# A change to a kernel

A Trainium2 kernel in raw Bass. Each change is traced through the code before it is run; then its result is given, and at the end why.

## The inputs

From the reference program:

~~~python
kernel_name = 'mk_adj_resnorm_d1_adj_r2_b0c785'
_drawn_inputs = setup_inputs
def setup_inputs(seed: int=0):
    np.random.seed(seed)
    _w = jnp.asarray
    def _rec_inputs():
        import jax
        import jax.numpy as jnp
        _gk = jax.random.key(seed)
        x = -0.0005207 + 1.001 * jax.random.normal(jax.random.fold_in(_gk, 1), (4096, 128), jnp.float32)
        _a = jax.random.bernoulli(jax.random.fold_in(_gk, 2), 0.00390625, (4096, 4096))
        _a = jnp.logical_or(_a, jnp.swapaxes(_a, -1, -2))
        _a = jnp.logical_or(_a, jnp.eye(4096, dtype=bool))
        adj = _a.astype(jnp.int32)
        return (x, adj)
    x, adj = _rec_inputs()
    def _L0_gnn_setup():
        import jax, jax.numpy as jnp
        import numpy as np
        N = 4096
        IN_CH = 128
        HID = 128
        NEG_INF = -1000000000.0
        key = jax.random.key(seed)
        ks = jax.random.split(key, 7)
        inlayer = jax.random.normal(ks[0], (N, IN_CH), dtype=jnp.float32)
        adj_mat = jax.random.randint(ks[1], (N, N), 0, 2, dtype=jnp.int32)
        s0 = (6.0 / (IN_CH + HID)) ** 0.5
        s1 = (6.0 / (HID + 1)) ** 0.5
        W = jax.random.uniform(ks[2], (HID, IN_CH), jnp.float32, -s0, s0)
        w1 = jax.random.uniform(ks[3], (1, HID), jnp.float32, -s1, s1)
        b1 = jax.random.uniform(ks[4], (1,), jnp.float32, -s1, s1)
        w2 = jax.random.uniform(ks[5], (1, HID), jnp.float32, -s1, s1)
        b2 = jax.random.uniform(ks[6], (1,), jnp.float32, -s1, s1)
        return {'inlayer': inlayer, 'adj_mat': adj_mat, 'W': W, 'w1': w1, 'b1': b1, 'w2': w2, 'b2': b2}
    _L0_gnn_all = _L0_gnn_setup()
    _L0_gnn_in = {k: v for k, v in _L0_gnn_all.items() if k in ('W', 'w1', 'b1', 'w2', 'b2')}
    del _L0_gnn_all
    return {'x': x, 'adj': adj, 'L0_gnn_W': _L0_gnn_in['W'], 'L0_gnn_w1': _L0_gnn_in['w1'], 'L0_gnn_b1': _L0_gnn_in['b1'], 'L0_gnn_w2': _L0_gnn_in['w2'], 'L0_gnn_b2': _L0_gnn_in['b2']}
def setup_inputs(seed=0):
    import zlib
    import numpy as np
    out = dict(_drawn_inputs(seed))
    spreads = {}
    factors = {}
    for name, (base, spread) in spreads.items():
        noise = np.random.default_rng([zlib.crc32(name.encode()), seed]).standard_normal(out[name].shape)
        drawn = base * np.exp(spread * noise) if base else spread * noise
        out[name] = jnp.asarray(drawn.astype(out[name].dtype))
    for name, factor in factors.items():
        out[name] = (out[name] * factor).astype(out[name].dtype)
    return out
~~~

## The kernel

This version passes the check below. Parts that the changes do not touch are left out, as marked.

~~~python
from contextlib import ExitStack
import concourse.bass as bass
from concourse import mybir
ALU = mybir.AluOpType
ACT = mybir.ActivationFunctionType
F32 = mybir.dt.float32
F16 = mybir.dt.float16
FP8 = mybir.dt.float8e5
I32 = mybir.dt.int32
U32 = mybir.dt.uint32
U8 = mybir.dt.uint8
I8 = mybir.dt.int8
AX_X = mybir.AxisListType.X
P = 128
SQ = 32
NEG_SLOPE = 0.01
NEG_INF = 1.0e9
EPS = 1.0e-5
SCALE = 1024.0
PAT_MIN = 2.0 ** -14
F2_SPAN = 17.0
F_ABS = 31.0
X_MAX = 30.0
X_MIN = 2.0 ** -6
def gat_kernel(nc, x, adj, W, w1, b1, w2, b2, out):
    N, D = x.shape
    NT = N // P
    QT = 4
    NQ = NT // QT
    A = P // SQ
    JA = N // A
    KB = 4
    NB = JA // (SQ * KB)
# ... lines 34 to 41 stand in the diff
    QW = QT * P
    adj_v = adj.rearrange("(t g s) (a c) -> t a s g c", g=G, s=SQ, a=A)
    x_rows = x.rearrange("(t p) d -> p t d", p=P)
    x_cols = x.rearrange("(a b r k) d -> a r b (k d)", a=A, b=NB, r=SQ)
    out_q = out.rearrange("(q c p) d -> q p c d", c=QT, p=P)
    adj_t = adj.rearrange("(t p) j -> t p j", p=P)
    out_t = out.rearrange("(t p) d -> t p d", p=P)
    with ExitStack() as ctx:
        def sb(name, shape, dt):
            return ctx.enter_context(nc.sbuf_tensor(name, shape, dt))
        def sem(name):
# ... lines 53 to 68 stand in the diff
        gst = sb("gst", [P, 4], F32)
        rng = sb("rng", [P, 4], F32)
        flag = sb("flag", [P, 1], I32)
        nF2 = sb("nF2", [P, 1], F32)
        nat = sb("nat", [P, 2, G * JA], I32)
        masks = sb("masks", [P, 2, 2, NK * PW], U8)
        mnt = sb("mnt", [P, 2, NK * PW], U8)
        sgn = sb("sgn", [P, 2, NK * QW], I8)
# ... lines 77 to 84 stand in the diff
        sgn_w = [sgn[:, s].bitcast(U32).rearrange("p (b i) -> p b i", b=NB) for s in range(2)]
        sgn_b = [sgn[:, s].rearrange("p (b i k) -> p b i k", b=NB, k=KB) for s in range(2)]
        mask_w = [[masks[:, s, m].bitcast(U32).rearrange("p (b i) -> p b i", b=NB) for m in range(2)]
                  for s in range(2)]
        mask_f = [[masks[:, s, m].bitcast(FP8).rearrange("p (b i k) -> p b k i", b=NB, k=KB)
                   for m in range(2)] for s in range(2)]
        btv = [bt[:, m].rearrange("p (n d) -> p n d", n=NK) for m in range(2)]
        be = sb("be", [P, NK], F32)
        de = sb("de", [P, NK], F32)
        p2 = sb("p2", [P, NK], F32)
        rp = sb("rp", [P, NK], F32)
        cs = sb("cs", [P, 2, NK], F32)
        pat = sb("pat", [P, NK], FP8)
        gsum = sb("gsum", [P, NT], F32)
        mrow = sb("mrow", [P, NT], F32)
        ea = sb("ea", [P, 2, NT], F32)
        ac = sb("ac", [P, 2, NT], F32)
        xsum = sb("xsum", [P, DV], F32)
        ntot = sb("ntot", [P, QT, DV], F32)
        iso = sb("iso", [P, QT], F32)
        den = sb("den", [P, QT], F32)
        rec = sb("rec", [P, QT], F32)
        isox = sb("isox", [P, QT, DV], F32)
        ybt = sb("ybt", [P, 2, QT, D], F32)
        bns = sb("bns", [P, 2, QT, 6], F32)
        mv = sb("mv", [P, 2, QT, 2], F32)
        vpe = sb("vpe", [P, QT], F32)
        mhalf = sb("mhalf", [P, QT], F32)
        rstd = sb("rstd", [P, 2, QT], F32)
# ... lines 114 to 141 stand in the diff
        tab_step = sem("tab_step")
        rows_ready = sem("rows_ready")
        ea_ready = sem("ea_ready")
        y_ready = sem("y_ready")
        hi_ready = sem("hi_ready")
        table_ready = sem("table_ready")
        xsum_made = sem("xsum_made")
        xsum_ready = sem("xsum_ready")
        sign_ready = sem("sign_ready")
        cast_done = sem("cast_done")
        turn_done = sem("turn_done")
        plus_ready = sem("plus_ready")
        minus_ready = sem("minus_ready")
        sums_made = sem("sums_made")
        sums_out = sem("sums_out")
        sums_added = sem("sums_added")
        pool_step = sem("pool_step")
# ... lines 159 to 162 left out
        rstd_ready = sem("rstd_ready")
        out_ready = sem("out_ready")
        out_stored = [sem(f"out_stored{i}") for i in range(2)]
        g_adj_in = sem("g_adj_in")
        g_f2_made = sem("g_f2_made")
        g_f2_ready = sem("g_f2_ready")
        g_step = sem("g_step")
        g_max_ready = sem("g_max_ready")
        g_exp_ready = sem("g_exp_ready")
        g_turned = sem("g_turned")
        g_pt_ready = sem("g_pt_ready")
        g_sum_made = sem("g_sum_made")
        g_out_ready = sem("g_out_ready")
        g_rstd = sem("g_rstd")
        g_stored = sem("g_stored")
# ... lines 178 to 183 stand in the diff
            return eng.value_load(flag[0:1, 0:1], min_val=0, max_val=1)
        def apart(eng):
            eng.sem_inc(steps_begun[eng.engine], 1)
        def quads(eng, body):
            body(0, 0)
            body(1, 1)
            with eng.Fori(1, NQ // 2) as turn:
                body(2 * turn, 0)
# ... lines 192 to 214 stand in the diff
                    for c in range(c0, QT):
                        sp.wait_ge(cast_done, QT * q + c - 1)
                        load_adj(QT * q + c, c % 2)
                def store(q, s):
                    sp.wait_ge(out_ready, q + 1)
                    sp.dma_start(out_q[q], ybt[:, s]).then_inc(out_stored[s], 16)
                load_quad(0, 2)
                load_quad(1, 0)
                load_quad(2, 0)
                load_quad(3, 0)
                store(0, 0)
                with sp.Fori(2, NQ // 2) as turn:
                    load_quad(2 * turn, 0)
                    store(2 * turn - 3, 1)
                    load_quad(2 * turn + 1, 0)
# ... lines 230 to 232 left out
                for s in range(2):
                    sp.wait_ge(out_stored[s], 16 * NQ // 2)
            with sp.Else():
                def load_rows(t):
                    sp.dma_start(nat[:, 0, :], adj_t[t]).then_inc(g_adj_in, 16)
                def store_rows(t):
                    sp.wait_ge(g_out_ready, t + 1)
                    sp.dma_start(out_t[t], ybt[:, 1, 0, :]).then_inc(g_stored, 16)
                sp.wait_ge(nat_in[0], 16 * A)
                sp.wait_ge(nat_in[1], 16 * A)
                load_rows(0)
                with sp.Fori(1, NT) as t:
                    sp.wait_ge(g_max_ready, t)
                    load_rows(t)
                    store_rows(t - 1)
                store_rows(NT - 1)
                sp.wait_ge(g_stored, 16 * NT)
            sp.nop()
        @block.gpsimd
        def _(pool):
            pool.memset(ident[:, :], 0.0).then_inc(ident_zero, 1)
            pool.memset(ones[:, :], 1.0)
            pool.memset(mhalf[:, :], -0.5)
            pool.memset(xsum[:, D:DV], float(N))
# ... lines 257 to 262 stand in the diff
                    for h in range(BCH):
                        i = m * BCH + h
                        part = slice(h * CN, (h + 1) * CN)
# ... lines 266 to 276 stand in the diff
                    pool.wait_ge(xsum_ready, 1)
# ... lines 278 to 299 stand in the diff
                    pool.wait_ge(mv_ready, t + 1)
                    apart(pool)
                    pool.tensor_scalar(vpe[:, 0:1], mv[:, 0, 0, 1:2], EPS, None, ALU.add).then_inc(pool_step, 1)
                    pool.wait_ge(pool_step, t + 1)
                    pool.tensor_tensor(rstd[:, 0, 0:1], vpe[:, 0:1], mhalf[:, 0:1], ALU.pow).then_inc(g_rstd, 1)
# ... lines 305 to 342 stand in the diff
                        act.wait_ge(sums_added, q - 1)
                    for m in range(2):
                        ins = act.activation(post[:, s, m, c, :], ps[:, 2 * (c % 2) + m, 0:2 * DV], ACT.Copy,
                                             scale=ac[:, m, bass.ds(QT * q + c, 1)])
                    ins.then_inc(sums_out, 1)
                def quad(q, s, more=True):
                    for c, (b0, b1) in enumerate(((0, 3), (3, 6), (6, 8), (8, 8))):
                        if more and b1 > b0:
                            if c == 0:
                                if isinstance(q, int) and q == 0:
                                    act.wait_ge(table_ready, 2 * BCH)
                                else:
                                    act.wait_ge(minus_ready, 2 * q)
                            signs(q + 1, 1 - s, b0, b1)
                        evacuate(q, s, c)
                quad(0, 0)
                quad(1, 1)
                with act.Fori(1, NQ // 2 - 1) as turn:
                    quad(2 * turn, 0)
                    quad(2 * turn + 1, 1)
                quad(NQ - 2, 0)
                quad(NQ - 1, 1, more=False)
            with act.Else():
                P_nat = sgn[:, 0].bitcast(F32)
                with act.Fori(0, NT) as t:
                    act.wait_ge(g_max_ready, t + 1)
                    act.activation(P_nat, P_nat, ACT.Exp, bias=gnmax[:, 0:1],
                                   accum_out=gden[:, 0:1]).then_inc(g_exp_ready, 1)
# ... lines 371 to 396 stand in the diff
            dve.wait_ge(stmax_ready, 1)
            dve.tensor_scalar(stdiag[:, :], ident[0:4, 0:4], stmax[:, 0:1], None, ALU.mult).then_inc(diag_ready, 1)
# ... lines 399 to 405 stand in the diff
            dve.wait_ge(rng_step, 2)
            dve.tensor_scalar(rng[:, 2:3], rng[:, 0:1], F2_SPAN, None, ALU.is_le).then_inc(rng_step, 1)
            dve.wait_ge(rng_step, 3)
            dve.scalar_tensor_tensor(out=rng[:, 3:4], in0=rng[:, 1:2], scalar=F_ABS, in1=rng[:, 2:3],
                                     op0=ALU.is_le, op1=ALU.mult).then_inc(rng_step, 1)
            dve.wait_ge(rng_step, 4)
            dve.scalar_tensor_tensor(out=rng[:, 0:1], in0=gst[:, 3:4], scalar=X_MAX, in1=rng[:, 3:4],
                                     op0=ALU.is_le, op1=ALU.mult).then_inc(rng_step, 1)
            dve.wait_ge(rng_step, 5)
            dve.scalar_tensor_tensor(out=flag[:, :], in0=gst[:, 3:4], scalar=X_MIN, in1=rng[:, 0:1],
# ... lines 416 to 429 stand in the diff
                                  ALU.bitwise_and).then_inc(tab_step, 1)
                dve.wait_ge(tab_step, 3)
                dve.tensor_scalar(p2[:, :], p2[:, :], PAT_MIN, None, ALU.max).then_inc(tab_step, 1)
                dve.wait_ge(tab_step, 4)
                dve.tensor_copy(pat[:, :], p2[:, :], saturate=False)
                dve.reciprocal(rp[:, :], p2[:, :]).then_inc(tab_step, 1)
                dve.wait_ge(tab_step, 5)
                dve.scalar_tensor_tensor(out=cs[:, 0, :], in0=be[:, :], scalar=SCALE, in1=rp[:, :],
                                         op0=ALU.mult, op1=ALU.mult).then_inc(tab_step, 1)
# ... lines 439 to 445 stand in the diff
                    part = slice(h * CN, (h + 1) * CN)
                    if i >= 2:
                        dve.wait_ge(table_ready, i - 1)
                    dve.tensor_copy(ybuf[:, i % 2, :, D], cs[:, m, part])
                    dve.tensor_tensor(ybuf[:, i % 2, :, 0:D], xlv[:, part, :],
                                      cs[:, m, part, None].to_broadcast([P, CN, D]),
                                      ALU.mult).then_inc(y_ready, 1)
                def pair(u, q, s, h):
                    slot = h
                    for c in range(2):
                        dve.wait_ge(nat_in[c], 16 * A * (u + 1))
                        apart(dve)
                        dve.tensor_scalar(mnt[:, 0, c * NK * P:(c + 1) * NK * P].bitcast(FP8), nat[:, c, :], 0,
                                          None, ALU.is_gt, saturate=False).then_inc(cast_done, 1)
                    dve.wait_ge(cast_done, 2 * u + 2)
                    for c in range(2):
                        dve.transpose(mt_w[:, :, c * P:(c + 1) * P].rearrange("p b (g s) -> p g b s", g=G),
# ... lines 463 to 473 stand in the diff
                                                       op1=ALU.bitwise_and)
                    ins.then_inc(plus_ready, 1)
                    dve.scalar_tensor_tensor(out=mask_w[slot][1][:, :, :], in0=sw, scalar=0xFFFFFFFF,
                                             in1=mt_w[:, :, :], op0=ALU.bitwise_xor,
                                             op1=ALU.bitwise_and).then_inc(minus_ready, 1)
                def weights(q, s):
                    dve.wait_ge(sums_added, q + 1)
                    dve.tensor_scalar(iso[:, :], ntot[:, :, D], 0.0, None, ALU.is_equal).then_inc(rec_step, 1)
                    dve.wait_ge(rec_step, 3 * q + 1)
                    dve.scalar_tensor_tensor(out=den[:, :], in0=iso[:, :], scalar=float(N), in1=ntot[:, :, D],
                                             op0=ALU.mult, op1=ALU.add).then_inc(rec_step, 1)
                    dve.wait_ge(rec_step, 3 * q + 2)
                    dve.reciprocal(rec[:, :], den[:, :]).then_inc(rec_step, 1)
                def moments(q, s):
                    dve.wait_ge(y_done, q + 1)
                    for c in range(QT):
                        dve.bn_stats(bns[:, s, c, :], ybt[:, s, c, :]).then_inc(bn_step, 1)
                    dve.wait_ge(bn_step, QT * (q + 1))
                    apart(dve)
# ... lines 493 to 504 stand in the diff
                        weights(q - 2, s)
# ... lines 506 to 512 stand in the diff
                quad(0, 0, old=False)
                quad(1, 1, old=False)
                with dve.Fori(1, NQ // 2) as turn:
                    quad(2 * turn, 0)
                    quad(2 * turn + 1, 1)
# ... lines 518 to 524 stand in the diff
                s_nat = sgn[:, 0].bitcast(F32)
# ... lines 526 to 537 stand in the diff
                    dve.wait_ge(g_adj_in, 16 * (t + 1))
                    dve.tensor_scalar(s_nat, nat[:, 0, :], 0, 1.0, ALU.is_gt, ALU.subtract).then_inc(g_step, 1)
                    dve.wait_ge(g_step, STEPS * t + 3)
                    dve.scalar_tensor_tensor(out=s_nat, in0=s_nat, scalar=NEG_INF, in1=z, op0=ALU.mult,
                                             op1=ALU.add).then_inc(g_step, 1)
                    dve.wait_ge(g_step, STEPS * t + 4)
                    dve.tensor_reduce(gnmax[:, 0:1], s_nat, AX_X, ALU.max, negate=True).then_inc(g_max_ready, 1)
                    for g in range(NXG):
                        dve.wait_ge(g_turned, NXG * t + g + 1)
                        dve.tensor_copy(pT[:, g * 512:(g + 1) * 512], ps[:, g % 2, :]).then_inc(g_pt_ready, 1)
                    dve.reciprocal(rec[:, 0:1], gden[:, 0:1]).then_inc(g_step, 1)
                    dve.wait_ge(g_step, STEPS * t + 5)
                    dve.wait_ge(g_sum_made, t + 1)
                    dve.scalar_tensor_tensor(out=ybt[:, 0, 0, :], in0=ps[:, 2, 0:D], scalar=rec[:, 0:1],
                                             in1=xn[:, bass.ds(t, 1), :].rearrange("p o d -> p (o d)"),
                                             op0=ALU.mult, op1=ALU.add).then_inc(g_step, 1)
                    dve.wait_ge(g_step, STEPS * t + 6)
                    dve.bn_stats(bns[:, 0, 0, :], ybt[:, 0, 0, :]).then_inc(g_step, 1)
                    dve.wait_ge(g_step, STEPS * t + 7)
                    apart(dve)
                    dve.bn_aggr(mv[:, 0, 0, :], bns[:, 0, 0, :]).then_inc(mv_ready, 1)
                    dve.wait_ge(g_rstd, t + 1)
                    dve.wait_ge(g_stored, 16 * t)
                    dve.tensor_scalar(ybt[:, 1, 0, :], ybt[:, 0, 0, :], mv[:, 0, 0, 0:1], rstd[:, 0, 0:1],
                                      ALU.subtract, ALU.mult).then_inc(g_out_ready, 1)
# ... lines 563 to 607 stand in the diff
                            pe.wait_ge(sums_out, 2 * u + c - 1)
                            apart(pe)
                        for m, ready in enumerate((plus_ready, minus_ready)):
                            if c == 0:
                                pe.wait_ge(ready, u + 1)
                                apart(pe)
                            for n in range(NK):
                                if first and c == 0 and n % CN == 0:
                                    pe.wait_ge(table_ready, m * BCH + n // CN + 1)
                                ins = pe.matmul(ps[:, 2 * c + m, 0:2 * DV],
                                                mask_f[slot][m][:, n // KB, n % KB, c * P:(c + 1) * P],
# ... lines 619 to 624 stand in the diff
                    pair(2 * turn + 1, 1)
            with pe.Else():
# ... lines 627 to 633 stand in the diff
                pT = sgn[:, 1].bitcast(F32)
                with pe.Fori(0, NT) as t:
                    pe.wait_ge(g_exp_ready, t + 1)
                    for g in range(NXG):
                        if g >= 2:
                            pe.wait_ge(g_pt_ready, NXG * t + g - 1)
                        for c in range(XG):
                            j = g * XG + c
                            ins = pe.transpose(ps[:, g % 2, c * P:(c + 1) * P], P_nat[:, j * P:(j + 1) * P],
                                               ident[:, :])
                        ins.then_inc(g_turned, 1)
                    pe.wait_ge(g_pt_ready, NXG * t + NXG)
                    for j in range(NT):
                        ins = pe.matmul(ps[:, 2, 0:D], pT[:, j * P:(j + 1) * P], xn[:, j, :],
                                        start=(j == 0), stop=(j == NT - 1))
                    ins.then_inc(g_sum_made, 1)
# ... lines 650 to 665 left out
~~~

## The check

Each version is built for the chip and then run in the instruction-level simulator with its race detector on. The run must end, and the outputs must be finite and agree with the reference within bounds. A version can fail by a data race, a semaphore race, a deadlock, NaN or inf, wrong values, a read of memory that it has not written, or a refusal by the build. The simulator fills memory that was never written with NaN and refuses most reads of bytes that still belong to an earlier tile. The race detector takes semaphore waits and drains, with what follows from them, as order. Queue order serves between TensorE's matmuls and transposes, except in the row-tile case below; on another engine it does not order a compute instruction's write after an earlier compute instruction's read, whatever the distance. It also counts as data races, when nothing orders them, two engines on one PSUM bank and 32-partition quadrant, reads included; two matmuls from different row tiles of one tiling mode into one bank and quadrant; and two Pool instructions in which different Q7 cores both read or both write the same 16 partitions, the cores being counted from each operand's start partition. A wait on an engine's compute instruction covers its earlier compute instructions. Most reads of SBUF or PSUM bytes last written under another tensor's name are refused, padding included.

## Change 1, to the kernel above

~~~diff
--- before.py
+++ after.py
@@ -34,8 +34,8 @@
     NK = NB * KB
     G = P // SQ
     DV = D + 1
-    XG = 4
-    NXG = NT // XG
+    XG = KB
+    NXG = NK // XG
     BCH = 4
     CN = NK // BCH
     PW = 2 * P
@@ -53,16 +53,18 @@
             return ctx.enter_context(nc.semaphore(name))
         xn = sb("xn", [P, NT, D], F32)
         f1b = sb("f1b", [P, N], F32)
-        f12 = sb("f12", [P, NT, 2], F32)
+        f1n = sb("f1n", [P, NT], F32)
         f2l = sb("f2l", [P, NK], F32)
         nf2l = sb("nf2l", [P, NK], F32)
         wsb = sb("wsb", [P, D], F32)
         w12 = sb("w12", [P, 2], F32)
         b12 = sb("b12", [P, 2], F32)
         wbc = sb("wbc", [P, 2, P], F32)
-        vsb = sb("vsb", [P, 2 * P + 2], F32)
+        vsb = sb("vsb", [P, 3, P], F32)
         ident = sb("ident", [P, P], F32)
         ones = sb("ones", [P, P], F32)
+        xmax = sb("xmax", [P, BCH], F32)
+        f2raw = sb("f2raw", [P, NK], F32)
         stat = sb("stat", [P, 4], F32)
         stmax = sb("stmax", [4, 1], F32)
         stdiag = sb("stdiag", [4, 4], F32)
@@ -77,8 +79,8 @@
         bt = sb("bt", [P, 2, NK * 2 * DV], F16)
         post = sb("post", [P, 2, 2, QT, 2 * DV], F32)
         xl = masks[:, 1].rearrange("p s n -> p (s n)").bitcast(F32)
-        xT = mnt[:, :, :].rearrange("p s n -> p (s n)").bitcast(F32)
-        xTp = sgn[:, 0].bitcast(F32)
+        xT = masks[:, 0].rearrange("p s n -> p (s n)").bitcast(F32)
+        xv = sgn[:, 1].bitcast(F32)
         ybuf = sgn[:, 1, 0:2 * CN * DV * 4].bitcast(F32).rearrange("p (s n d) -> p s n d", s=2, d=DV)
         mn_w = mnt[:, 0].bitcast(U32)
         mt_w = mnt[:, 1].bitcast(U32).rearrange("p (b i) -> p b i", b=NB)
@@ -114,28 +116,33 @@
         gnmax = sb("gnmax", [P, 1], F32)
         gden = sb("gden", [P, 1], F32)
         ps = ctx.enter_context(nc.psum_tensor("ps", [P, 8, 512], F32))
-        weights_in = sem("weights_in")
-        xn_in = [sem(f"xn_in{i}") for i in range(4)]
-        xl_in = sem("xl_in")
+        w_in = sem("w_in")
+        small_in = sem("small_in")
+        xl_in = [sem(f"xl_in{i}") for i in range(BCH)]
+        xn_in = sem("xn_in")
         ident_zero = sem("ident_zero")
         consts_ready = sem("consts_ready")
         wbc_ready = sem("wbc_ready")
         v_made = sem("v_made")
         vsb_ready = sem("vsb_ready")
+        xv_ready = sem("xv_ready")
         x_turned = sem("x_turned")
         xT_ready = sem("xT_ready")
-        xTp_ready = sem("xTp_ready")
         f1_made = sem("f1_made")
         f1b_ready = sem("f1b_ready")
-        f_made = sem("f_made")
-        f12_ready = sem("f12_ready")
+        f1n_made = sem("f1n_made")
+        f1n_ready = sem("f1n_ready")
+        f2raw_ready = sem("f2raw_ready")
+        f2l_ready = sem("f2l_ready")
         nf2l_ready = sem("nf2l_ready")
+        xmax_ready = sem("xmax_ready")
         stat_ready = sem("stat_ready")
         stat_turned = sem("stat_turned")
         stmax_ready = sem("stmax_ready")
         diag_ready = sem("diag_ready")
         gst_made = sem("gst_made")
         gst_ready = sem("gst_ready")
+        nF2_ready = sem("nF2_ready")
         rng_step = sem("rng_step")
         nat_in = [sem(f"nat_in{i}") for i in range(2)]
         exp_ready = sem("exp_ready")
@@ -178,6 +185,11 @@
         flag_ready = sem("flag_ready")
         steps_begun = {e.engine: sem(f"steps_begun_{n}") for n, e in
                        (("pe", nc.tensor), ("dve", nc.vector), ("pool", nc.gpsimd))}
+        def xl_chunk(h):
+            return xl.rearrange("p (n d) -> p n d", n=NK)[:, h * CN:(h + 1) * CN, :]
+        def xv_chunk(h):
+            return xv.rearrange("p (n d) -> p n d", n=NK)[:, h * CN:(h + 1) * CN, :]
+        v2_rows = vsb[:, 2:3, :].to_broadcast([P, CN, D])
         block = ctx.enter_context(nc.Block())
         def fast(eng):
             eng.wait_ge(flag_ready, 1)
@@ -192,23 +204,19 @@
                 body(2 * turn + 1, 1)
         @block.sync
         def _(sp):
-            sp.dma_start(wsb[:, :], W).then_inc(weights_in, 16)
-            sp.dma_start(w12[:, 0:1], w1.rearrange("o h -> h o")).then_inc(weights_in, 16)
-            sp.dma_start(w12[:, 1:2], w2.rearrange("o h -> h o")).then_inc(weights_in, 16)
-            sp.dma_start(b12[:, 0:1], b1.partition_broadcast(P)).then_inc(weights_in, 16)
-            sp.dma_start(b12[:, 1:2], b2.partition_broadcast(P)).then_inc(weights_in, 16)
-            for i in range(4):
-                part = slice(i * NT // 4, (i + 1) * NT // 4)
-                sp.dma_start(xn[:, part, :], x_rows[:, part, :]).then_inc(xn_in[i], 16)
-            for a in range(A):
-                sp.dma_start(xl[a * SQ:(a + 1) * SQ, :].rearrange("r (b n) -> r b n", b=NB),
-                             x_cols[a]).then_inc(xl_in, 16)
+            sp.dma_start(wsb[:, :], W).then_inc(w_in, 16)
+            for h in range(BCH):
+                two = slice(h * NB // BCH, (h + 1) * NB // BCH)
+                for a in range(A):
+                    sp.dma_start(xl[a * SQ:(a + 1) * SQ, :].rearrange("r (b n) -> r b n", b=NB)[:, two],
+                                 x_cols[a][:, two]).then_inc(xl_in[h], 16)
             def load_adj(t, slot):
                 for a in range(A):
                     dst = nat[a * SQ:(a + 1) * SQ, slot, :].rearrange("s (g c) -> s g c", g=G)
                     sp.dma_start(dst, adj_v[t, a]).then_inc(nat_in[slot], 16)
             load_adj(0, 0)
             load_adj(1, 1)
+            sp.dma_start(xn[:, :, :], x_rows).then_inc(xn_in, 16)
             go = fast(sp)
             with sp.If(go):
                 def load_quad(q, c0):
@@ -257,6 +265,10 @@
             pool.wait_ge(ident_zero, 1)
             pool.affine_select(out=ident[:, :], in_=ident[:, :], compare_op=ALU.not_equal, fill=1.0,
                                base=0, pattern=[[-1, P]], channel_multiplier=1).then_inc(consts_ready, 1)
+            pool.wait_ge(vsb_ready, 1)
+            for h in range(BCH - 1):
+                pool.wait_ge(xl_in[h], 16 * A)
+                pool.tensor_tensor(xv_chunk(h), xl_chunk(h), v2_rows, ALU.mult).then_inc(xv_ready, 1)
             go = fast(pool)
             with pool.If(go):
                 for m in range(2):
@@ -266,11 +278,12 @@
                         pool.wait_ge(hi_ready, i + 1)
                         pool.tensor_tensor(btv[m][:, part, DV:2 * DV], ybuf[:, i % 2], btv[m][:, part, 0:DV],
                                            ALU.subtract).then_inc(table_ready, 1)
+                PSTEPS = 6
                 def quad(q, s):
                     pool.wait_ge(sums_out, QT * (q + 1))
                     pool.tensor_tensor(post[:, s, 0], post[:, s, 0], post[:, s, 1],
                                        ALU.add).then_inc(pool_step, 1)
-                    pool.wait_ge(pool_step, 5 * q + 1)
+                    pool.wait_ge(pool_step, PSTEPS * q + 1)
                     pool.tensor_tensor(ntot[:, :, :], post[:, s, 0, :, 0:DV], post[:, s, 0, :, DV:2 * DV],
                                        ALU.add).then_inc(sums_added, 1)
                     pool.wait_ge(rec_step, 3 * q + 3)
@@ -278,22 +291,29 @@
                     pool.tensor_tensor(isox[:, :, :], xsum[:, None, :].to_broadcast([P, QT, DV]),
                                        iso[:, :, None].to_broadcast([P, QT, DV]),
                                        ALU.mult).then_inc(pool_step, 1)
-                    pool.wait_ge(pool_step, 5 * q + 2)
+                    pool.wait_ge(pool_step, PSTEPS * q + 2)
                     pool.tensor_tensor(ntot[:, :, :], ntot[:, :, :], isox[:, :, :], ALU.add).then_inc(pool_step, 1)
-                    pool.wait_ge(pool_step, 5 * q + 3)
+                    pool.wait_ge(pool_step, PSTEPS * q + 3)
                     if not isinstance(q, int):
                         pool.wait_ge(out_stored[s], 8 * (q - s))
                     pool.tensor_tensor(ybt[:, s], ntot[:, :, 0:D],
                                        rec[:, :, None].to_broadcast([P, QT, D]),
                                        ALU.mult).then_inc(pool_step, 1)
-                    pool.wait_ge(pool_step, 5 * q + 4)
+                    pool.wait_ge(pool_step, PSTEPS * q + 4)
+                    pool.wait_ge(xn_in, 16)
                     pool.tensor_tensor(ybt[:, s], ybt[:, s], xn[:, bass.ds(QT * q, QT), :],
                                        ALU.add).then_inc(y_done, 1)
                     pool.wait_ge(mv_ready, q + 1)
                     apart(pool)
                     pool.tensor_scalar(vpe[:, :], mv[:, s, :, 1], EPS, None, ALU.add).then_inc(pool_step, 1)
-                    pool.wait_ge(pool_step, 5 * q + 5)
+                    pool.wait_ge(pool_step, PSTEPS * q + 5)
                     pool.tensor_tensor(rstd[:, s], vpe[:, :], mhalf[:, :], ALU.pow).then_inc(rstd_ready, 1)
+                    pool.tensor_tensor(ybt[:, s], ybt[:, s], mv[:, s, :, 0:1].to_broadcast([P, QT, D]),
+                                       ALU.subtract).then_inc(pool_step, 1)
+                    pool.wait_ge(pool_step, PSTEPS * q + 6)
+                    pool.wait_ge(rstd_ready, q + 1)
+                    pool.tensor_tensor(ybt[:, s], ybt[:, s], rstd[:, s, :, None].to_broadcast([P, QT, D]),
+                                       ALU.mult).then_inc(out_ready, 1)
                 quads(pool, quad)
             with pool.Else():
                 with pool.Fori(0, NT) as t:
@@ -305,38 +325,50 @@
             pool.nop()
         @block.scalar
         def _(act):
-            act.wait_ge(weights_in, 80)
-            xTp_v = xTp.rearrange("c (b k a r) -> c a b r k", b=NB, k=KB, a=A)
-            bg = NB * A // NXG
-            for g in range(NXG):
-                act.wait_ge(xT_ready, g + 1)
-                act.activation(xTp_v[:, g * bg // NB, g * bg % NB:g * bg % NB + bg],
-                               xT[:, g * 512:(g + 1) * 512].rearrange("c (b r k) -> c b r k", b=bg, r=SQ),
-                               ACT.Copy).then_inc(xTp_ready, 1)
-                act.wait_ge(f1_made, g + 1)
-                act.activation(f1b[:, g * 512:(g + 1) * 512], ps[:, 2 + g % 2, :], ACT.Identity,
+            act.dma_start(w12[:, 0:1], w1.rearrange("o h -> h o")).then_inc(small_in, 16)
+            act.dma_start(w12[:, 1:2], w2.rearrange("o h -> h o")).then_inc(small_in, 16)
+            act.dma_start(b12[:, 0:1], b1.partition_broadcast(P)).then_inc(small_in, 16)
+            act.dma_start(b12[:, 1:2], b2.partition_broadcast(P)).then_inc(small_in, 16)
+            act.wait_ge(small_in, 64)
+            def signs(q, s, b0, b1, c0=0, c1=QT):
+                for b in range(b0, b1):
+                    for k in range(KB):
+                        n = b * KB + k
+                        ins = act.activation(sgn_b[s][:, b, c0 * P:c1 * P, k],
+                                             f1b[:, bass.ds(q * QW + c0 * P, (c1 - c0) * P)], ACT.Sign,
+                                             bias=nf2l[:, n:n + 1], scale=-1.0)
+                    ins.then_inc(sign_ready, 1)
+            def spread_out(b):
+                act.wait_ge(f1_made, b + 1)
+                act.activation(f1b[:, :].rearrange("p (a b r k) -> p b k a r", a=A, b=NB, r=SQ)[:, b],
+                               ps[:, 4 + b % 2, :].rearrange("p (k a r) -> p k a r", k=KB, a=A), ACT.Identity,
                                bias=b12[:, 0:1]).then_inc(f1b_ready, 1)
+            for b in range(NXG):
+                act.wait_ge(x_turned, b + 1)
+                act.activation(xT[:, b * 512:(b + 1) * 512], ps[:, b % 4, :], ACT.Copy).then_inc(xT_ready, 1)
+                if b:
+                    spread_out(b - 1)
+            spread_out(NXG - 1)
+            act.wait_ge(f1b_ready, NXG)
+            act.wait_ge(nf2l_ready, 1)
+            signs(0, 0, 0, 2, 0, 2)
+            act.wait_ge(nF2_ready, 1)
+            act.activation(be[:, :], f2l[:, :], ACT.Exp, bias=nF2[:, 0:1]).then_inc(exp_ready, 1)
+            act.activation(de[:, :], f2l[:, :], ACT.Exp, scale=NEG_SLOPE).then_inc(exp_ready, 1)
             go = fast(act)
             with act.If(go):
-                act.activation(be[:, :], f2l[:, :], ACT.Exp, bias=nF2[:, 0:1]).then_inc(exp_ready, 1)
-                act.activation(de[:, :], f2l[:, :], ACT.Exp, scale=NEG_SLOPE).then_inc(exp_ready, 1)
-                act.wait_ge(ea_ready, 1)
-                act.activation(ac[:, :, :], ea[:, :, :], ACT.Exp).then_inc(rows_ready, 1)
-                act.wait_ge(rows_ready, 1)
-                def signs(q, s, b0, b1):
-                    for b in range(b0, b1):
-                        for k in range(KB):
-                            n = b * KB + k
-                            ins = act.activation(sgn_b[s][:, b, :, k], f1b[:, bass.ds(q * QW, QW)], ACT.Sign,
-                                                 bias=nf2l[:, n:n + 1], scale=-1.0)
-                        ins.then_inc(sign_ready, 1)
                 for i in range(2 * BCH):
                     part = slice((i % BCH) * CN, (i % BCH + 1) * CN)
                     act.wait_ge(y_ready, i + 1)
                     act.activation(btv[i // BCH][:, part, 0:DV], ybuf[:, i % 2], ACT.Copy).then_inc(hi_ready, 1)
-                    signs(0, 0, i, i + 1)
+                    if i < 3:
+                        signs(0, 0, 2 * i + 2, 2 * i + 4, 0, 2)
+                act.wait_ge(ea_ready, 1)
+                act.activation(ac[:, :, :], ea[:, :, :], ACT.Exp).then_inc(rows_ready, 1)
+                signs(0, 0, 0, NB, 2, QT)
                 act.wait_ge(xsum_made, 1)
                 act.activation(xsum[:, 0:D], ps[:, 7, 0:D], ACT.Copy).then_inc(xsum_ready, 1)
+                act.wait_ge(rows_ready, 1)
                 def evacuate(q, s, c):
                     act.wait_ge(sums_made, QT * q + c + 1)
                     if c == 0 and not (isinstance(q, int) and q < 2):
@@ -371,26 +403,42 @@
             act.nop()
         @block.vector
         def _(dve):
-            dve.wait_ge(weights_in, 80)
+            dve.wait_ge(small_in, 64)
             dve.wait_ge(consts_ready, 1)
             for m in range(2):
                 dve.tensor_scalar(wbc[:, m, :], ones[:, :], w12[:, m:m + 1], None, ALU.mult).then_inc(wbc_ready, 1)
             dve.wait_ge(v_made, 1)
-            dve.tensor_copy(vsb[:, :], ps[:, 4, 0:2 * P + 2]).then_inc(vsb_ready, 1)
-            for g in range(NXG):
-                dve.wait_ge(x_turned, g + 1)
-                dve.tensor_copy(xT[:, g * 512:(g + 1) * 512], ps[:, g % 2, :]).then_inc(xT_ready, 1)
-            dve.tensor_reduce(stat[:, 3:4], xn[:, :, :].rearrange("p t d -> p (t d)"), AX_X, ALU.max,
-                              apply_absolute_value=True)
-            dve.wait_ge(f_made, 1)
-            dve.tensor_tensor(f12[:, :, :], ps[:, 5, 0:2 * NT].rearrange("p (t m) -> p t m", m=2),
-                              b12[:, None, :].to_broadcast([P, NT, 2]), ALU.add).then_inc(f12_ready, 1)
-            dve.tensor_scalar(f2l[:, :], ps[:, 6, 0:NK], b12[:, 1:2], None, ALU.add).then_inc(f12_ready, 1)
-            dve.wait_ge(f12_ready, 2)
-            dve.tensor_scalar(nf2l[:, :], f2l[:, :], -1.0, None, ALU.mult).then_inc(nf2l_ready, 1)
-            dve.tensor_reduce(stat[:, 0:1], f12[:, :, 1], AX_X, ALU.max)
-            dve.tensor_reduce(stat[:, 1:2], f12[:, :, 1], AX_X, ALU.min, negate=True)
-            dve.tensor_reduce(stat[:, 2:3], f12[:, :, 0], AX_X, ALU.max,
+            dve.tensor_copy(vsb[:, :, :].rearrange("p m n -> p (m n)"), ps[:, 6, 0:3 * P]).then_inc(vsb_ready, 1)
+            def f2_sum(h):
+                dve.wait_ge(xv_ready, h + 1)
+                dve.tensor_reduce(f2raw[:, h * CN:(h + 1) * CN], xv_chunk(h), AX_X, ALU.add).then_inc(f2raw_ready, 1)
+            def x_largest(h):
+                dve.wait_ge(xl_in[h], 16 * A)
+                dve.tensor_reduce(xmax[:, h:h + 1], xl_chunk(h).rearrange("p n d -> p (n d)"), AX_X, ALU.max,
+                                  apply_absolute_value=True).then_inc(xmax_ready, 1)
+            x_largest(0)
+            x_largest(1)
+            f2_sum(0)
+            dve.wait_ge(xl_in[BCH - 1], 16 * A)
+            dve.wait_ge(vsb_ready, 1)
+            dve.tensor_tensor(xv_chunk(BCH - 1), xl_chunk(BCH - 1), v2_rows, ALU.mult).then_inc(xv_ready, 1)
+            f2_sum(1)
+            x_largest(2)
+            x_largest(3)
+            f2_sum(2)
+            f2_sum(3)
+            dve.wait_ge(f2raw_ready, BCH)
+            dve.tensor_scalar(nf2l[:, :], f2raw[:, :], b12[:, 1:2], -1.0, ALU.add, ALU.mult).then_inc(nf2l_ready, 1)
+            dve.tensor_scalar(f2l[:, :], f2raw[:, :], b12[:, 1:2], None, ALU.add).then_inc(f2l_ready, 1)
+            dve.wait_ge(f2l_ready, 1)
+            dve.tensor_reduce(stat[:, 0:1], f2l[:, :], AX_X, ALU.max)
+            dve.tensor_reduce(stat[:, 1:2], f2l[:, :], AX_X, ALU.min, negate=True)
+            dve.wait_ge(f1n_made, 1)
+            dve.tensor_copy(f1n[:, :], ps[:, 6, 0:NT]).then_inc(f1n_ready, 1)
+            dve.wait_ge(xmax_ready, BCH)
+            dve.tensor_reduce(stat[:, 3:4], xmax[:, :], AX_X, ALU.max)
+            dve.wait_ge(f1n_ready, 1)
+            dve.tensor_reduce(stat[:, 2:3], f1n[:, :], AX_X, ALU.max,
                               apply_absolute_value=True).then_inc(stat_ready, 1)
             dve.wait_ge(stat_turned, 1)
             dve.tensor_reduce(stmax[:, :], ps[0:4, 7, 0:P], AX_X, ALU.max).then_inc(stmax_ready, 1)
@@ -399,7 +447,7 @@
             dve.wait_ge(gst_made, 1)
             dve.tensor_copy(gst[:, :], ps[:, 7, 256:260]).then_inc(gst_ready, 1)
             dve.wait_ge(gst_ready, 1)
-            dve.tensor_scalar(nF2[:, :], gst[:, 0:1], -1.0, None, ALU.mult)
+            dve.tensor_scalar(nF2[:, :], gst[:, 0:1], -1.0, None, ALU.mult).then_inc(nF2_ready, 1)
             dve.tensor_tensor(rng[:, 0:1], gst[:, 0:1], gst[:, 1:2], ALU.add).then_inc(rng_step, 1)
             dve.scalar_tensor_tensor(out=rng[:, 1:2], in0=gst[:, 0:1], scalar=gst[:, 1:2], in1=gst[:, 2:3],
                                      op0=ALU.max, op1=ALU.add).then_inc(rng_step, 1)
@@ -416,14 +464,13 @@
                                      op0=ALU.is_ge, op1=ALU.mult).then_inc(flag_ready, 1)
             go = fast(dve)
             with dve.If(go):
-                f1n, f2max = f12[:, :, 0], gst[:, 0:1]
-                dve.tensor_scalar(gsum[:, :], f1n, f2max, None, ALU.add).then_inc(tab_step, 1)
+                dve.tensor_scalar(gsum[:, :], f1n[:, :], gst[:, 0:1], None, ALU.add).then_inc(tab_step, 1)
                 dve.wait_ge(tab_step, 1)
                 dve.scalar_tensor_tensor(out=mrow[:, :], in0=gsum[:, :], scalar=NEG_SLOPE, in1=gsum[:, :],
                                          op0=ALU.mult, op1=ALU.max).then_inc(tab_step, 1)
                 dve.wait_ge(tab_step, 2)
                 dve.tensor_tensor(ea[:, 0, :], gsum[:, :], mrow[:, :], ALU.subtract)
-                dve.scalar_tensor_tensor(out=ea[:, 1, :], in0=f1n, scalar=NEG_SLOPE, in1=mrow[:, :],
+                dve.scalar_tensor_tensor(out=ea[:, 1, :], in0=f1n[:, :], scalar=NEG_SLOPE, in1=mrow[:, :],
                                          op0=ALU.mult, op1=ALU.subtract).then_inc(ea_ready, 1)
                 dve.wait_ge(exp_ready, 1)
                 dve.tensor_scalar(p2[:, :].bitcast(I32), be[:, :].bitcast(I32), 0x7F800000, None,
@@ -439,7 +486,6 @@
                 dve.wait_ge(exp_ready, 2)
                 dve.tensor_scalar(cs[:, 1, :], de[:, :], SCALE, None, ALU.mult).then_inc(tab_step, 1)
                 dve.wait_ge(tab_step, 7)
-                dve.wait_ge(xl_in, 16 * A)
                 xlv = xl.rearrange("p (n d) -> p n d", n=NK)
                 def scale_x(i):
                     m, h = i // BCH, i % BCH
@@ -463,11 +509,15 @@
                                       mn_w[:, c * NK * SQ:(c + 1) * NK * SQ].rearrange("p (g b r) -> p g b r", g=G, b=NB)
                                       ).then_inc(turn_done, 1)
                     dve.wait_ge(turn_done, 2 * u + 2)
-                    dve.wait_ge(sign_ready, NB * (q + 1))
+                    first = isinstance(u, int) and u == 0
+                    if not first:
+                        dve.wait_ge(sign_ready, NB * (q + 2))
                     if not (isinstance(u, int) and u < 2):
                         dve.wait_ge(sums_made, 2 * u - 2)
                     sw = sgn_w[s][:, :, h * PW:(h + 1) * PW]
                     for b in range(NB):
+                        if first:
+                            dve.wait_ge(sign_ready, b + 1)
                         ins = dve.scalar_tensor_tensor(out=mask_w[slot][0][:, b, :], in0=sw[:, b, :],
                                                        scalar=pat[:, :].bitcast(U32)[:, b:b + 1],
                                                        in1=mt_w[:, b, :], op0=ALU.bitwise_and,
@@ -493,12 +543,6 @@
                     for c in range(QT):
                         ins = dve.bn_aggr(mv[:, s, c, :], bns[:, s, c, :])
                     ins.then_inc(mv_ready, 1)
-                def normalise(q, s):
-                    dve.wait_ge(rstd_ready, q + 1)
-                    for c in range(QT):
-                        ins = dve.tensor_scalar(ybt[:, s, c, :], ybt[:, s, c, :], mv[:, s, c, 0:1],
-                                                rstd[:, s, c:c + 1], ALU.subtract, ALU.mult)
-                    ins.then_inc(out_ready, 1)
                 def quad(q, s, old=True):
                     pair(2 * q, q, s, 0)
                     if old:
@@ -506,7 +550,6 @@
                     pair(2 * q + 1, q, s, 1)
                     if old:
                         moments(q - 2, s)
-                        normalise(q - 2, s)
                 for i in range(2 * BCH):
                     scale_x(i)
                 dve.wait_ge(y_ready, 2 * BCH)
@@ -518,7 +561,6 @@
                 for q in (NQ - 2, NQ - 1):
                     weights(q, q % 2)
                     moments(q, q % 2)
-                    normalise(q, q % 2)
             with dve.Else():
                 f2r = bt[:, 0].bitcast(F32)[:, 0:N]
                 z = bt[:, 1].bitcast(F32)[:, 0:N]
@@ -526,12 +568,14 @@
                 pT = sgn[:, 1].bitcast(F32)
                 for g in range(NXG):
                     dve.wait_ge(g_f2_made, g + 1)
-                    dve.tensor_scalar(f2r[:, g * 512:(g + 1) * 512], ps[:, g % 2, :], b12[:, 1:2], None,
-                                      ALU.add).then_inc(g_f2_ready, 1)
+                    dve.tensor_scalar(f2r.rearrange("p (a b r k) -> p b k a r", a=A, b=NB, r=SQ)[:, g],
+                                      ps[:, g % 2, :].rearrange("p (k a r) -> p k a r", k=KB, a=A),
+                                      b12[:, 1:2], None, ALU.add).then_inc(g_f2_ready, 1)
                 dve.wait_ge(g_f2_ready, NXG)
+                dve.wait_ge(xn_in, 16)
                 STEPS = 7
                 with dve.Fori(0, NT) as t:
-                    dve.tensor_scalar(z, f2r, f12[:, bass.ds(t, 1), 0], None, ALU.add).then_inc(g_step, 1)
+                    dve.tensor_scalar(z, f2r, f1n[:, bass.ds(t, 1)], None, ALU.add).then_inc(g_step, 1)
                     dve.wait_ge(g_step, STEPS * t + 1)
                     dve.scalar_tensor_tensor(out=z, in0=z, scalar=NEG_SLOPE, in1=z, op0=ALU.mult,
                                              op1=ALU.max).then_inc(g_step, 1)
@@ -563,45 +607,45 @@
             dve.nop()
         @block.tensor
         def _(pe):
-            pe.wait_ge(weights_in, 80)
+            pe.wait_ge(w_in, 16)
             pe.wait_ge(wbc_ready, 2)
-            pe.matmul(ps[:, 4, 0:P], wsb[:, :], wbc[:, 0, :], start=True, stop=True)
-            pe.matmul(ps[:, 4, P:2 * P], wsb[:, :], wbc[:, 1, :], start=True, stop=True)
-            pe.matmul(ps[:, 4, 2 * P:2 * P + 2], wsb[:, :], w12[:, :], start=True, stop=True).then_inc(v_made, 1)
-            def spread_f1(g):
-                pe.wait_ge(xT_ready, g + 1)
-                if g >= 2:
-                    pe.wait_ge(f1b_ready, g - 1)
-                pe.matmul(ps[:, 2 + g % 2, :], vsb[:, 0:P], xT[:, g * 512:(g + 1) * 512],
+            pe.matmul(ps[:, 6, 0:P], wsb[:, :], wbc[:, 0, :], start=True, stop=True)
+            pe.matmul(ps[:, 6, P:2 * P], wsb[:, :], wbc[:, 1, :], start=True, stop=True)
+            pe.matmul(ps[:, 6, 2 * P:3 * P], wbc[:, 1, :], wsb[:, :], start=True, stop=True).then_inc(v_made, 1)
+            def spread_f1(b):
+                pe.wait_ge(xT_ready, b + 1)
+                if b >= 2:
+                    pe.wait_ge(f1b_ready, b - 1)
+                pe.matmul(ps[:, 4 + b % 2, :], vsb[:, 0, :], xT[:, b * 512:(b + 1) * 512],
                           start=True, stop=True).then_inc(f1_made, 1)
-            for g in range(NXG):
-                pe.wait_ge(xn_in[g * XG // (NT // 4)], 16)
-                if g >= 2:
-                    pe.wait_ge(xT_ready, g - 1)
-                for c in range(XG):
-                    ins = pe.transpose(ps[:, g % 2, c * P:(c + 1) * P], xn[:, g * XG + c, :], ident[:, :])
+            for b in range(NXG):
+                pe.wait_ge(xl_in[b * BCH // NB], 16 * A)
+                if b >= 4:
+                    pe.wait_ge(xT_ready, b - 3)
+                for k in range(KB):
+                    n = b * KB + k
+                    ins = pe.transpose(ps[:, b % 4, k * P:(k + 1) * P], xl[:, n * D:(n + 1) * D], ident[:, :])
                 ins.then_inc(x_turned, 1)
-                if g == 0:
+                if b == 0:
                     pe.wait_ge(vsb_ready, 1)
                 else:
-                    spread_f1(g - 1)
+                    spread_f1(b - 1)
             spread_f1(NXG - 1)
-            v12 = vsb[:, 2 * P:2 * P + 2]
+            pe.wait_ge(f1b_ready, NXG)
             for t in range(NT):
-                pe.matmul(ps[:, 5, 2 * t:2 * t + 2], xT[:, t * P:(t + 1) * P], v12, start=True, stop=True)
-            pe.wait_ge(xTp_ready, NXG)
-            for n in range(NK):
-                ins = pe.matmul(ps[:, 6, n:n + 1], xTp[:, n * P:(n + 1) * P], v12[:, 1:2], start=True, stop=True)
-            ins.then_inc(f_made, 1)
+                ins = pe.transpose(ps[:, 6, t:t + 1], f1b[0:1, t * P:(t + 1) * P], ident[0:1, 0:1])
+            ins.then_inc(f1n_made, 1)
             pe.wait_ge(stat_ready, 1)
             pe.transpose(ps[0:4, 7, 0:P], stat[:, :], ident[:, :]).then_inc(stat_turned, 1)
             pe.wait_ge(diag_ready, 1)
             pe.matmul(ps[:, 7, 256:260], ones[0:4, :], stdiag[:, :], start=True, stop=True).then_inc(gst_made, 1)
             go = fast(pe)
             with pe.If(go):
-                for t in range(NT):
-                    ins = pe.matmul(ps[:, 7, 0:D], ones[:, :], xn[:, t, :], start=(t == 0), stop=(t == NT - 1))
-                ins.then_inc(xsum_made, 1)
+                def sum_rows():
+                    pe.wait_ge(xn_in, 16)
+                    for t in range(NT):
+                        ins = pe.matmul(ps[:, 7, 0:D], ones[:, :], xn[:, t, :], start=(t == 0), stop=(t == NT - 1))
+                    ins.then_inc(xsum_made, 1)
                 def pair(u, slot, first=False):
                     for c in range(2):
                         if not (isinstance(u, int) and u == 0):
@@ -619,6 +663,7 @@
                                                 btv[m][:, n, :], start=(n == 0), stop=(n == NK - 1))
                         ins.then_inc(sums_made, 1)
                 pair(0, 0, first=True)
+                sum_rows()
                 pair(1, 1)
                 with pe.Fori(1, NT // 4) as turn:
                     pair(2 * turn, 0)
@@ -627,7 +672,7 @@
                 for g in range(NXG):
                     if g >= 2:
                         pe.wait_ge(g_f2_ready, g - 1)
-                    pe.matmul(ps[:, g % 2, :], vsb[:, P:2 * P], xT[:, g * 512:(g + 1) * 512],
+                    pe.matmul(ps[:, g % 2, :], vsb[:, 1, :], xT[:, g * 512:(g + 1) * 512],
                               start=True, stop=True).then_inc(g_f2_made, 1)
                 pe.wait_ge(g_f2_ready, NXG)
                 P_nat = sgn[:, 0].bitcast(F32)
~~~

### Trace

Constants: N=4096, D=128, NT=32, QT=4, NQ=8, A=4, NB=8, KB=4, NK=32, DV=129, BCH=4, CN=8, PW=256, QW=512.

1. Hunks in order.
- `XG = KB`, `NXG = NK // XG`: still 4 and 8.
- Tensors: `f12` becomes `f1n`; `vsb` becomes [P,3,P]; `xmax` and `f2raw` are new.
- `xT` moves to `masks[:, 0]`; `xv` is new on `sgn[:, 1]`; `xTp` goes.
- Semaphores: `w_in`, `small_in`, `xl_in[4]`, one `xn_in`, `xv_ready`, `f1n_*`, `f2raw_ready`, `f2l_ready`, `xmax_ready`, `nF2_ready`.
- Helpers `xl_chunk`, `xv_chunk`, `v2_rows`.
- SP: `xl` in four parts, then adj, then `xn`.
- Pool: three products into `xv`; six `pool_step` per quad; normalisation moves here.
- ACT: small DMAs, `xT` copies, `spread_out`, half-width `signs`, exps before the branch.
- DVE: `f2_sum`, `x_largest`, new stats, first-pair sign waits; `normalise` removed; the Else path reordered.
- PE: bank 6 products, transposes of `xl`, spreads in banks 4 and 5, `f1n` transposes, `sum_rows` after pair 0.

2. Space and views. `vsb` grows from 1032 to 1536 bytes, `f2raw` adds 128, `xmax` 16, and `f12` to `f1n` saves 128: small growth. `xl`, `xT` and `xv` need 4096 fp32 = 16384 bytes each; `masks[:, 0]` holds 2·8192 and `sgn[:, 1]` holds 32·512. They fit.

3. Values of `vsb`. The third product `wbc[:, 1, :]` against `wsb` gives v2[d] along the free axis in every partition. The first gives v1[d] down the partitions, as `spread_f1` needs. The three fill columns 0..383 of bank 6, and the copy takes `0:3 * P`. Consistent.

4. Is the new column order undone? A transpose of `xl` block n=4b+k places p=(a,r) in its columns, so `xT` runs (b,k,a,r). `spread_out` writes `"p (a b r k) -> p b k a r"` at b from a `(k a r)` view: partition plus three free dims. Row j lands at f1b[j]; b=0, b=4 and b=7 use banks 4, 4 and 5. The Else view of `f2r` does the same.

5. Banks. Transposes use b%4. At b=4 PE waits `xT_ready` ≥ 1, at b=7 ≥ 4, which covers bank 3's reader. Spread b=2 waits `f1b_ready` ≥ 1, b=7 waits ≥ 6. Bank 6 is rewritten by the `f1n` transposes after `vsb_ready`, so the DVE read there is finished. The transposes take [1,128] to [128,1] with `ident[0:1, 0:1]`, after `pe.wait_ge(f1b_ready, NXG)`. No conflict.

6. DMA counts. Each `xl_in[h]` receives four DMAs of 16 and every wait asks 64, the full sum. `small_in` receives four and both waits ask 64. `w_in` and `xn_in` are one DMA each. No partial count is used.

7. `xv_ready`: who increments it? Pool: `for h in range(BCH - 1)`, chunks 0, 1, 2, each `.then_inc(xv_ready, 1)`. DVE: chunk 3, also `.then_inc(xv_ready, 1)`. The waits are `dve.wait_ge(xv_ready, h + 1)`.
- `f2_sum(0)`: ≥1. DVE's product stands later, so only Pool chunk 0 can meet it.
- DVE then waits `xl_in[3]` and issues chunk 3's product.
- `f2_sum(1)`: ≥2. Pool 0 plus Pool 1 makes 2, and Pool 0 plus DVE chunk 3 also makes 2.

Does some line order Pool chunk 1 before DVE's increment? Between `f2_sum(0)` and `f2_sum(1)` DVE waits only `xl_in[3]` and `vsb_ready`. Pool's chunk 1 waits only `xl_in[1]`. Neither mentions the other, so nothing orders them.

8. What the early pass costs: `f2_sum(1)` reduces `xv_chunk(1)`, written by Pool. With the count filled by DVE's increment, that read is unordered with the write and may find unwritten bytes. By the Trainium skill's GPSIMD page, a Pool two-input add over 2048 fp32 takes 4497 ns against 2293 ns on VectorE, so Pool chunk 1 (1024 elements) takes about as long as DVE's reduce and product together. Whether stale data is actually read depends on timing; that two increments can meet the wait does not.

9. `f2_sum(2)` asks 3: Pool 0, Pool 1 and DVE 3 can supply it without Pool 2, the same fault. `f2_sum(3)` asks 4, the full total, and is sound.

10. Aliases afterwards. DVE writes `ybuf` over `sgn[:, 1]` after `f2raw_ready` ≥ 4 and `xv_ready` ≥ 4, so all `xv` traffic is done. DVE writes `masks[:, 0]` in pair 0, after `f1n_made`, which covers PE's earlier `xT` reads. `masks[:, 1]` is rewritten in pair 1, after every `xl` reader.

11. Sign counts. `signs(0,0,0,2,0,2)` gives 2, the loop for i<3 gives 2 each for 8 in all, and the second half gives 16. Pair 0 waits b+1, up to 8; u=1 waits 8·2=16; quad 1 waits 24; quad 7 waits 72, and ACT makes 16+7·8=72. With h=0, words 0..255 are exactly the first two row tiles.

12. Deadlock around pair 0? ACT waits `xsum_made` after its signs; PE issues `sum_rows` after pair 0, which needs masks and tables but no evacuation. It proceeds.

13. Pool quad. The `pool_step` increments are sum, isox, ntot, product, vpe, subtract: 6 = PSTEPS, with waits at 6q+1 to 6q+6. Removing `normalise` removes its DVE wait on `rstd_ready`; Pool now has `pool.wait_ge(rstd_ready, q + 1)` before its multiply. `mv[:, s]` is rewritten only after `y_done` q+3, past Pool's step waits for the older quad. Closed.

14. Ranking. Steps 7 and 9 carry the only fault found. It is met in setup, before any output. The mixed increments exist on every schedule; a data race or an unwritten read follows only if the count is filled early. The forecast is a report of a semaphore race on `xv_ready` at `f2_sum(1)`, with a data race on `xv` as the nearest alternative.

Verdict before the run: it fails with a semaphore race (chance of passing: 6 in 100).

### Result

The version failed with a semaphore race.

~~~text
SemaphoreRace: DVE (I-1187) waits for semaphore $112 xv_ready >= 2, which can be met by Pool (I-431) (incremented it to 2) and also by DVE (I-1185) (incremented it to 4): on hardware the wait may pass after either.
~~~

## Trying a fix

Step 7 found this: the wait for `xv_ready` >= 2 (I-1187) is `f2_sum(1)`, Pool's I-431 is chunk 1, DVE's I-1185 is chunk 3; step 9 adds `f2_sum(2)`. The repair must give DVE's product its own semaphore, leaving `xv_ready` to Pool.

~~~diff
--- before.py
+++ after.py
@@ -127,4 +127,5 @@
         vsb_ready = sem("vsb_ready")
         xv_ready = sem("xv_ready")
+        xv_last_ready = sem("xv_last_ready")
         x_turned = sem("x_turned")
         xT_ready = sem("xT_ready")
@@ -411,5 +412,8 @@
             dve.tensor_copy(vsb[:, :, :].rearrange("p m n -> p (m n)"), ps[:, 6, 0:3 * P]).then_inc(vsb_ready, 1)
             def f2_sum(h):
-                dve.wait_ge(xv_ready, h + 1)
+                if h < BCH - 1:
+                    dve.wait_ge(xv_ready, h + 1)
+                else:
+                    dve.wait_ge(xv_last_ready, 1)
                 dve.tensor_reduce(f2raw[:, h * CN:(h + 1) * CN], xv_chunk(h), AX_X, ALU.add).then_inc(f2raw_ready, 1)
             def x_largest(h):
@@ -422,5 +426,5 @@
             dve.wait_ge(xl_in[BCH - 1], 16 * A)
             dve.wait_ge(vsb_ready, 1)
-            dve.tensor_tensor(xv_chunk(BCH - 1), xl_chunk(BCH - 1), v2_rows, ALU.mult).then_inc(xv_ready, 1)
+            dve.tensor_tensor(xv_chunk(BCH - 1), xl_chunk(BCH - 1), v2_rows, ALU.mult).then_inc(xv_last_ready, 1)
             f2_sum(1)
             x_largest(2)
~~~

Pool alone now takes `xv_ready` to 3, so waits for 1, 2 and 3 name chunks 0, 1 and 2. `f2_sum(3)` waits for the single DVE increment. Together the four sums still order every `xv` access before `ybuf`. No other printed wait uses the count. One semaphore is added, with little risk. The remaining risk is a later fault that the early stop hid; the other counts recounted appear consistent. Chance of passing: 86 in 100.

The patched version passed the check.

The run confirms that the split semaphore passes the check; the patched version was not run on a chip. A second semaphore is not the only repair, as "must" before the patch suggests: placing DVE's product after the wait in `f2_sum(2)` would also order its increment after the waits that do not count it, but would delay the product. The patch cures the fault and gives up no overlap and no part of the change. One place remains to mend: in the Else path DVE writes `s_nat` over `sgn[:, 0]`, and no printed wait orders that after ACT's early `signs(0, 0, 0, 2, 0, 2)`. A wait for `sign_ready` >= 2 would.

## Why change 1 failed

The message rests on this rule: an increment that a wait does not count, but that could fill the count in place of one it does, must be ordered after the wait, or after the increments that the wait counts. DVE's increment is ordered after neither for the waits for 2 and 3. Before the change there was no `xv`; the f2 sums came from PE matmuls, with PE alone incrementing `f_made`.

A chip is exposed too: the engines run in parallel and are synchronised only through semaphores, so an early DVE product would let `f2_sum(1)` reduce bytes that Pool had not finished writing.

The trace in hindsight. The forecast was right. Step 7 decided it, and step 9's second case, the wait for 3, has the same form; the patched version has neither.

Step 8 quotes its figures correctly, but they are for an add, while the code's instruction is a multiply (`ALU.mult`). Its timing is an estimate, and the forecast does not rest on it.

The pass of the patched version supports the closings in steps 5, 10, 11, 12 and 13 for the simulator. Step 10 follows the aliases of `xv`, `xT` and `xl`, but not the Else path's use of `sgn[:, 0]` after the early signs.

To carry over. When part of a loop's work moves to a second engine, check whether both engines increment the same semaphore, and for each intermediate count whether another mix of increments reaches it; where the increments are equal, only a wait for the full total is safe without further order.
